# Cross-attention over eight batches, then routed and shared expert feed-forward

A Trainium2 kernel in raw Bass, and a series of changes to it. Each change is traced through the code, then its result is given.

The first phase steps through eight batches of 512 tokens: three normalisations, attention with split high and low operands, and router logits. The second phase runs 24 groups, eight of the shared expert with four token tiles each and sixteen routed experts with five, through gate, up and down products. Weight chunks, 17 per job, pass through six raw buffers and a ring of 22 slots, where ScalarE makes the high half `wh` and Pool the low half `wl`; in a job's last chunk rows 64 to 127 of `wl` hold the high half, and those of `wh` the low half, made by the vector engine. Each engine runs its own program, and counting semaphores such as `s_wh`, `s_wl`, `s_gu`, `s_hh` and `s_hl` order them. Both phases lay their buffers over one SBUF region, so the second phase waits for attention steps before it writes.

## The inputs

The reference program's inputs, by name, type and shape:

~~~text
x: float32 [8, 512, 512]
ctx_1024: float32 [8, 512, 512]
L0_attn_queries: float32 [4, 128, 512]
L0_attn_combiners: float32 [4, 512, 128]
L0_xattn_Wq: float32 [512, 512]
L0_xattn_bq: float32 [512]
L0_xattn_Wk: float32 [512, 512]
L0_xattn_bk: float32 [512]
L0_xattn_Wv: float32 [512, 512]
L0_xattn_bv: float32 [512]
L0_ffn_router_w: float32 [512, 16]
L0_ffn_router_b: float32 [16]
L0_ffn_w_gate: float32 [16, 512, 704]
L0_ffn_w_up: float32 [16, 512, 704]
L0_ffn_w_down: float32 [16, 704, 512]
L0_ffn_sw_gate: float32 [512, 704]
L0_ffn_sw_up: float32 [512, 704]
L0_ffn_sw_down: float32 [704, 512]
~~~

## The kernel

This version passes the check below. Parts that the changes do not touch are left out, as marked.

~~~python
from contextlib import ExitStack
import concourse.bass as bass
from concourse import mybir
F32 = mybir.dt.float32
F32R = mybir.dt.float32r
BF16 = mybir.dt.bfloat16
I32 = mybir.dt.int32
U32 = mybir.dt.uint32
ALU = mybir.AluOpType
ACT = mybir.ActivationFunctionType
AX_X = mybir.AxisListType.X
P = 128
B, S, D = 8, 512, 512
NT = S // P
NC = D // P
H = NC
N = B * S
E, K, F = 16, 2, 704
CAP = -(-5 * N * K // (4 * E))
ET = CAP // P
NSLOT = E * ET
FC = -(-F // P)
FH = F - (FC - 1) * P
GU = 2 * (FC - 1) + 1
WC = GU + FC
PAD = CAP
EPS = 1e-5
SCALE = float(D) ** -0.5
BANKS = 8
ROWS = 98
XS = 3
def three_pass(pe, out, parts, between=()):
    last = None
    todo = []
    for lh, ll, rh, rl in parts:
        todo += [(lh, rh), (lh, rl), (ll, rh)]
    for i, (left, right) in enumerate(todo):
        last = pe.matmul(out, left, right, start=(i == 0), stop=(i == len(todo) - 1))
        if i % 3 == 2 and between:
            between.pop(0)()
    return last
def build(nc, a):
    Y = nc.dram_tensor("tokens_normed", (N + PAD, D), F32, kind="Internal").ap()
    with ExitStack() as ctx:
        def sb(name, shape, dt):
            return ctx.enter_context(nc.sbuf_tensor(name, shape, dt))
        base, _ = nc.bump_sbuf(ROWS * D * 4)
        placed = []
        def at(row, shape, dt=F32):
            placed.append(row)
            return nc.alloc_sbuf_tensor_at(f"buffer{len(placed)}", [P] + shape, dt, offset=base + int(row * D * 4))
        shared = {
# ... lines 53 to 55 left out
            "ps": [ctx.enter_context(nc.psum_tensor(f"ps{i}", [P, 512], F32)) for i in range(BANKS)],
# ... lines 57 to 59 left out
def phase1(nc, ctx, a, Y, shared, at):
# ... lines 61 to 63 left out
    def sb(name, shape, dt):
        return ctx.enter_context(nc.sbuf_tensor(name, shape, dt))
    def sem(name):
        return ctx.enter_context(nc.semaphore(name))
    BANK = {"Y1T": (0, 1, 2, 3), "V": (4, 5, 6, 7), "Y2T": (0, 1, 2, 3), "L": (0,), "Q": (4, 5, 6, 7),
# ... lines 69 to 71 left out
    LAST_BANK = {"Y2T": (5, 6, 7, 4), "L": (4,), "X": (5,), "Z": (4,)}
    def bank_of(step, b, i=0):
        return ps[(LAST_BANK if b == B - 1 and step in LAST_BANK else BANK)[step][i]]
    s_mm = {k: ctx.enter_context(nc.semaphore(f"s_mm_{k}")) for k in BANK}
    s_ev = {k: ctx.enter_context(nc.semaphore(f"s_ev_{k}")) for k in BANK}
    def filled(eng, step, b, i=0):
        eng.wait_ge(s_mm[step], len(BANK[step]) * b + i + 1)
    def drained(eng, step, b, i=0):
        if 0 <= b < B:
            eng.wait_ge(s_ev[step], len(BANK[step]) * b + i + 1)
    WH, WL = at(22, [NC, D], F32R), at(26, [NC, D], F32R)
    VWH, VWL = at(30, [NC, D], F32R), at(34, [NC, D], F32R)
    QT = at(0, [H, H, P])
    CT = at(4, [H, H * P])
# ... lines 86 to 100 left out
    G = at(12, [H * P])
    M = at(13, [H * P])
# ... lines 103 to 155 left out
    def sync(sp):
        def load_x(b):
            if b >= XS:
                sp.wait_ge(s_out, 16 * (b - XS + 1))
            sp.dma_start(x[b % XS][:], a["x"][b].rearrange("(t p) d -> p t d", p=P)).then_inc(s_x[b % XS], 16)
        load_x(0)
        for dst, src in ((bias_col[:, 0:NC], a["bq"].rearrange("(c p) -> p c", p=P)),
                         (bias_col[:, NC:2 * NC], a["bk"].rearrange("(c p) -> p c", p=P)),
                         (bv_all[:], a["bv"].partition_broadcast(P)),
                         (rb_all[:], a["rb"].partition_broadcast(P)),
                         (rw[:], a["rw"].rearrange("(c p) e -> p c e", p=P))):
            with nc.allow_non_contiguous_dma(reason="a few columns of biases"):
                sp.dma_start(dst, src).then_inc(s_small, 16)
        sp.dma_start(prob[:], a["WqT"].rearrange("(c p) n -> p c n", p=P)).then_inc(s_wraw[0], 16)
        sp.dma_start(wk_raw[:], a["WkT"].rearrange("(c p) n -> p c n", p=P)).then_inc(s_wraw[1], 16)
        sp.dma_start(y2[:], a["Wv"].rearrange("(c p) n -> p c n", p=P)).then_inc(s_wraw[2], 16)
        sp.dma_start(CT[:], a["CT"]).then_inc(s_w, 16)
        sp.dma_start(QT[:], a["QT"]).then_inc(s_w, 16)
        load_x(1)
        load_x(2)
        def step(name, b):
            if name == "C":
                if b >= 1:
                    sp.wait_ge(s_cl, NC * b)
                sp.dma_start(craw[:], a["ctxT"][b].rearrange("(c p) k -> p c k", p=P)).then_inc(s_c, 16)
            if name == "PV":
                rows = slice(b * S, (b + 1) * S)
                sp.wait_ge(s_y2, NT * (b + 1))
                sp.wait_ge(s_yout, 16 * b)
                sp.dma_start(Y[rows, :].rearrange("(t p) d -> p t d", p=P), y2[:]).then_inc(s_yout, 16)
                sp.wait_ge(s_base, NT * (b + 1))
                sp.wait_ge(s_out, 16 * b)
                sp.dma_start(out[rows, :].rearrange("(t p) d -> p t d", p=P), x[b % XS][:]).then_inc(s_out, 16)
                if b + XS < B:
                    load_x(b + XS)
        return step
    def gpsimd(pool):
        n_pool = [0]
        def link(ins):
            n_pool[0] += 1
            ins.then_inc(s_pool, 1)
            pool.wait_ge(s_pool, n_pool[0])
        link(pool.memset(ident[:], 0.0))
        pool.affine_select(out=ident[:], in_=ident[:], compare_op=ALU.not_equal, fill=1.0, base=0,
                           pattern=[[-1, P]], channel_multiplier=1).then_inc(s_const, 1)
        link(pool.memset(before[:], 1.0))
        pool.affine_select(out=before[:], in_=before[:], compare_op=ALU.is_gt, fill=0.0, base=0,
                           pattern=[[1, P]], channel_multiplier=-1).then_inc(s_const, 1)
        pool.memset(ones[:], 1.0).then_inc(s_const, 1)
        pool.memset(count[:], 0.0).then_inc(s_const, 1)
        pool.memset(slot_list[:], 0.0).then_inc(s_const, 1)
        pool.memset(magic[:], 0x5F3759E0).then_inc(s_const, 1)
        pool.iota(iota_lo[:], [[1, P]], 0, 0, True).then_inc(s_const, 1)
        pool.iota(iota_e[:], [[1, E]], 0, 0, True).then_inc(s_const, 1)
        pool.iota(token_no[:], [[P, B * NT]], 0, 1, True).then_inc(s_const, 1)
        pool.iota(pad_no[:], [[0, E], [P, ET]], N, 1, True).then_inc(s_const, 1)
        pool.memset(vh[:, 0, :].bitcast(F32), 0.0).then_inc(s_zero, 1)
        pool.wait_ge(s_zero, 1)
        for dst in (Y, out):
            pool.dma_start(dst[N:N + PAD, :].rearrange("(t p) d -> p t d", p=P),
                           vh[:, 0, :].bitcast(F32).unsqueeze(1).to_broadcast([P, PAD // P, D])).then_inc(s_pad, 16)
        pool.wait_ge(s_pad, 32)
        def step(name, b):
            if name == "C":
                if b >= 1:
                    filled(pool, "SC", b - 1, NT - 1)
                for c in range(NC):
                    pool.wait_ge(s_ch, NC * b + c + 1)
                    pool.tensor_tensor(cl[:, c, :], craw[:, c, :], ch[:, c, :].bitcast(F32),
                                       ALU.subtract).then_inc(s_cl, 1)
            if name == "PV":
                for t in range(NT):
                    pool.wait_ge(s_y2, NT * b + t + 1)
                    pool.tensor_tensor(x[b % XS][:, t, :], x[b % XS][:, t, :], y2[:, t, :],
                                       ALU.add).then_inc(s_base, 1)
            if name == "LN1":
                for t in range(NT):
                    pool.wait_ge(s_y1, NT * b + t + 1)
                    pool.tensor_tensor(x[b % XS][:, t, :], x[b % XS][:, t, :], bv_all[:], ALU.add)\
                        .then_inc(s_xb, 1)
        return step
    def scalar(act):
        def copy(dst, src):
            return act.activation(dst, src, ACT.Copy)
        def normalise(k, dst, b, done):
            act.wait_ge(s_stat[k], b + 1)
            for t in range(NT):
                act.activation(dst[:, t, :], x[b % XS][:, t, :], ACT.Identity, bias=shift[k][:, t:t + 1],
                               scale=rstd[k][:, t:t + 1]).then_inc(done, 1)
        def normalise_x2(b):
            if b >= 1:
                act.wait_ge(s_yout, 16 * b)
                act.wait_ge(s_base, NT * b)
                filled(act, "Y2T", b - 1, NC - 1)
            normalise(2, y2, b, s_y2)
        def step(name, b):
            if name == "LN0":
                if b >= 1:
                    filled(act, "Y1T", b - 1, NC - 1)
                    act.wait_ge(s_krow, b)
                normalise(0, y, b, s_y0)
            if name == "T":
                for q in range(H):
                    filled(act, "T", b, q)
                    bank = bank_of("T", b, q)
                    copy(y[:, q, :], bank[:]).then_inc(s_ev["T"], 1)
            if name == "M":
                filled(act, "M", b)
                bank = bank_of("M", b, 0)
                copy(M[:], bank[:]).then_inc(s_ev["M"], 1)
            if name == "LN1":
                filled(act, "M", b)
                normalise(1, y, b, s_y1)
            if name == "LN2" and b == B - 1:
                normalise_x2(b)
            if name == "INIT":
                act.wait_ge(s_wraw[2], 16)
                for c in range(NC):
                    copy(VWH[:, c, :], y2[:, c, :]).then_inc(s_wh, 1)
                for c in range(NC):
                    filled(act, "W", 0, c)
                    bank = bank_of("W", b, c)
                    copy(WH[:, c, :], bank[:]).then_inc(s_whi, 1)
            if name == "Y1T":
                for c in range(NC):
                    filled(act, "Y1T", b, c)
                    bank = bank_of("Y1T", b, c)
                    copy(y1h[:, c, :], bank[:]).then_inc(s_y1h, 1)
            if name == "Y2T":
                for c in range(NC):
                    filled(act, "Y2T", b, c)
                    bank = bank_of("Y2T", b, c)
                    copy(prob[:, c, :], bank[:]).then_inc(s_ev["Y2T"], 1)
            if name == "L":
                act.wait_ge(s_lg, b + 1)
                for t in range(NT):
# ... lines 292 to 299 left out
            if name == "G":
                filled(act, "G", b)
                bank = bank_of("G", b, 0)
                copy(G[:], bank[:]).then_inc(s_ev["G"], 1)
                for c in range(NC):
                    filled(act, "YT", b, c)
                    bank = bank_of("YT", b, c)
                    copy(yT[:, c, :], bank[:]).then_inc(s_ev["YT"], 1)
            if name == "SC":
                for t in range(NT):
# ... lines 310 to 314 left out
            if name == "PT":
                for c in range(NT):
                    filled(act, "PT", b, c)
                    bank = bank_of("PT", b, c)
                    copy(ph[:, c, :], bank[:]).then_inc(s_ph, 1)
            if name == "C":
                act.wait_ge(s_c, 16 * (b + 1))
                if b >= 1:
                    filled(act, "SC", b - 1, NT - 1)
                for c in range(NC):
                    copy(ch[:, c, :], craw[:, c, :]).then_inc(s_ch, 1)
            if name == "V":
                for t in range(NT):
                    filled(act, "V", b, t)
                    bank = bank_of("V", b, t)
                    copy(vh[:, t, :], bank[:]).then_inc(s_vh, 1)
                    if t == 1 and b >= 1:
                        normalise_x2(b - 1)
        return step
    def vector(dve):
        n_dve = [0]
        def link(ins):
            n_dve[0] += 1
            ins.then_inc(s_dve, 1)
            dve.wait_ge(s_dve, n_dve[0])
        def inverse_deviation(k):
            link(dve.tensor_scalar(veps[:], mv[:, :, 1], EPS, None, ALU.add))
            link(dve.tensor_scalar(rstd[k][:].bitcast(I32), veps[:].bitcast(I32), 1, -1,
                                   ALU.logical_shift_right, ALU.bitwise_xor))
            link(dve.tensor_tensor(rstd[k][:].bitcast(I32), rstd[k][:].bitcast(I32), magic[:], ALU.add))
            for _ in range(3):
                link(dve.tensor_tensor(rt[:], rstd[k][:], rstd[k][:], ALU.mult))
                link(dve.scalar_tensor_tensor(rt[:], rt[:], -0.5, veps[:], ALU.mult, ALU.mult))
                link(dve.scalar_tensor_tensor(rstd[k][:], rt[:], 1.5, rstd[k][:], ALU.add, ALU.mult))
        def deviations(k, b, used):
            src = x[b % XS]
            for t in range(NT):
                last = dve.bn_stats(stats[:, t, :], src[:, t, :])
            link(last)
            for t in range(NT):
                last = dve.bn_aggr(mv[:, t, :], stats[:, t, :])
            link(last)
            dve.wait_ge(used, NT * b)
            inverse_deviation(k)
            dve.scalar_tensor_tensor(shift[k][:], mv[:, :, 0], -1.0, rstd[k][:], ALU.mult, ALU.mult)\
                .then_inc(s_stat[k], 1)
        dve.wait_ge(s_const, 10)
        dve.wait_ge(s_small, 16 * 5)
        for c in range(NC):
            last = dve.tensor_copy(M[:, c * P:(c + 1) * P], bias_col[:, NC + c:NC + c + 1].to_broadcast([P, P]))
        last.then_inc(s_bkb, 1)
        def step(name, b):
            if name == "INIT":
                for c in range(NC):
                    dve.wait_ge(s_wh, c + 1)
                    last = dve.tensor_tensor(VWL[:, c, :], y2[:, c, :], VWH[:, c, :].bitcast(F32), ALU.subtract)
                last.then_inc(s_wh, 1)
                for c in range(NC):
                    dve.wait_ge(s_whi, c + 1)
                    filled(dve, "W", 0, c)
                    bank = bank_of("W", b, c)
                    dve.tensor_tensor(WL[:, c, :], bank[:], WH[:, c, :].bitcast(F32), ALU.subtract).then_inc(s_ev["W"], 1)
                filled(dve, "KR", 0)
                bank = bank_of("KR", b, 0)
                dve.tensor_copy(key_row[:], bank[:]).then_inc(s_ev["KR"], 1)
                filled(dve, "QB", 0)
                bank = bank_of("QB", b, 0)
                dve.tensor_copy(qbias[:], bank[:, 0:2 * NC + 1]).then_inc(s_ev["QB"], 1)
                drained(dve, "QB", 0)
            if name == "LN0":
# ... lines 385 to 394 left out
            if name == "V":
                for t in range(NT):
                    dve.wait_ge(s_vh, NT * b + t + 1)
                    bank = bank_of("V", b, t)
                    dve.tensor_tensor(vl[:, t, :], bank[:], vh[:, t, :].bitcast(F32), ALU.subtract)\
                        .then_inc(s_ev["V"], 1)
            if name == "KROW":
                dve.wait_ge(s_y1, NT * (b + 1))
                if b >= 1:
                    filled(dve, "PT", b - 1, NT - 1)
                for t in range(NT):
                    last = dve.tensor_tensor_reduce(krow_products[:, t, :], y[:, t, :], key_row[:], 1.0, 0.0,
                                                    ALU.mult, ALU.add, krow[:, t:t + 1])
                link(last)
                dve.tensor_scalar(krow[:], krow[:], qbias[:, 2 * NC:2 * NC + 1], None, ALU.add)\
                    .then_inc(s_krow, 1)
            if name == "Y1T":
                for c in range(NC):
                    dve.wait_ge(s_y1h, NC * b + c + 1)
                    filled(dve, "Y1T", b, c)
                    bank = bank_of("Y1T", b, c)
                    dve.tensor_tensor(y1l[:, c, :], bank[:], y1h[:, c, :].bitcast(F32), ALU.subtract).then_inc(s_ev["Y1T"], 1)
            if name == "Q":
                for c in range(NC):
# ... lines 419 to 421 left out
                    dve.scalar_tensor_tensor(ql[:, c, :], bank[:], qbias[:, 2 * c:2 * c + 1],
                                                   qh[:, c, :].bitcast(F32), ALU.add, ALU.subtract).then_inc(s_ev["Q"], 1)
            if name == "SC":
                dve.wait_ge(s_krow, b + 1)
                for t in range(NT):
                    filled(dve, "SC", b, t)
# ... lines 428 to 430 left out
                    dve.tensor_scalar(nbias[:, t:t + 1], mr[:, t:t + 1], krow[:, t:t + 1], -SCALE,
                                      ALU.subtract, ALU.mult).then_inc(s_nb, 1)
            if name == "PT":
                for c in range(NT):
                    dve.wait_ge(s_ph, NT * b + c + 1)
                    filled(dve, "PT", b, c)
                    bank = bank_of("PT", b, c)
                    dve.tensor_tensor(pl[:, c, :], bank[:], ph[:, c, :].bitcast(F32), ALU.subtract).then_inc(s_ev["PT"], 1)
            if name == "PV":
                drained(dve, "SC", b, NT - 1)
                link(dve.reciprocal(rinv[:], rsum[:]))
                for t in range(NT):
# ... lines 443 to 445 left out
                    dve.scalar_tensor_tensor(x[b % XS][:, t, :], bank[:], rinv[:, t:t + 1],
                                                   x[b % XS][:, t, :], ALU.mult, ALU.add).then_inc(s_ev["PV"], 1)
            if name == "LN2":
                drained(dve, "PV", b, NT - 1)
                deviations(2, b, s_y2)
            if name == "L":
                filled(dve, "L", b)
                bank = bank_of("L", b, 0)
                dve.tensor_tensor(lg[:], bank[:, 0:NT * E].rearrange("p (t e) -> p t e", e=E),
                                        rb_all[:].unsqueeze(1).to_broadcast([P, NT, E]), ALU.add).then_inc(s_ev["L"], 1)
                drained(dve, "L", b)
                dve.tensor_reduce(lmax[:], lg[:], AX_X, ALU.max, negate=True).then_inc(s_lg, 1)
# ... lines 458 to 530 left out
    def tensor(pe):
        def f32_group(out, pairs):
            for i, (left, right) in enumerate(pairs):
                last = pe.matmul(out, left, right, start=(i == 0), stop=(i == len(pairs) - 1))
            return last
        def transposes(step, b, src, c):
            for t in range(NT):
                last = pe.transpose(bank_of(step, b, c)[:, t * P:(t + 1) * P], src[:, t, c * P:(c + 1) * P],
                                    ident[:])
            last.then_inc(s_mm[step], 1)
        def logit_products(b):
            def product(t, c):
                ins = pe.matmul(bank_of("L", b)[:, t * E:(t + 1) * E], prob[:, c, t * P:(t + 1) * P], rw[:, c, :],
                                start=(c == 0), stop=(c == NC - 1))
                if (t, c) == (NT - 1, NC - 1):
                    ins.then_inc(s_mm["L"], 1)
            return [lambda t=t, c=c: product(t, c) for t in range(NT) for c in range(NC)]
        pe.wait_ge(s_const, 10)
        def step(name, b):
            if name == "INIT":
                pe.wait_ge(s_wraw[0], 16)
                pe.wait_ge(s_wraw[1], 16)
                pe.wait_ge(s_bkb, 1)
                pe.wait_ge(s_small, 16 * 5)
                qb = bank_of("QB", b)
                for c in range(NC):
# ... lines 557 to 567 left out
                last.then_inc(s_mm["KR"], 1)
                last_qb.then_inc(s_mm["QB"], 1)
            if name == "V":
                if b == 0:
                    pe.wait_ge(s_wh, NC + 1)
                pe.wait_ge(s_cl, NC * (b + 1))
                drained(pe, "PV", b - 1, 3)
# ... lines 575 to 594 left out
            if name == "Q":
# ... lines 596 to 600 left out
                for c in range(NC):
# ... lines 602 to 605 left out
                    three_pass(pe, bank_of("Q", b, c)[:], [(WH[:, j, cols], WL[:, j, cols], y1h[:, j, :], y1l[:, j, :])
                                                           for j in range(NC)],
                               logits if c > 0 else []).then_inc(s_mm["Q"], 1)
                while logits:
                    logits.pop(0)()
# ... lines 611 to 676 left out
            if name == "PV":
                drained(pe, "PT", b, NT - 1)
                for t in range(NT):
                    cols = slice(t * P, (t + 1) * P)
                    three_pass(pe, bank_of("PV", b, t)[:], [(ph[:, c, cols], pl[:, c, cols], vh[:, c, :], vl[:, c, :])
                                                            for c in range(NT)]).then_inc(s_mm["PV"], 1)
            if name == "Z":
                drained(pe, "A", b + 2, 0)
# ... lines 685 to 693 left out
def phase2(nc, ctx, a, Y, shared, at, attn):
# ... lines 695 to 697 left out
    RING = 22
    RAW = 6
    TMP = 3
    def sem(name):
        return ctx.enter_context(nc.semaphore(name))
    ps = shared["ps"]
    gate_bank = [ps[0], ps[2]]
    up_bank = [ps[1], ps[3]]
    down_bank = [ps[4], ps[5]]
    x_bank = [ps[6], ps[7]]
    wraw = [at(i, [D]) for i in range(RAW)]
    wh = [at(6 + 2 * i, [D], F32R) for i in range(RING)]
    wl = [at(7 + 2 * i, [D], F32R) for i in range(RING)]
    xn = [at(52, [ET, D]), at(84, [ET, D])]
    xh, xl = at(57, [NC, CAP], F32R), at(62, [NC, CAP], F32R)
    hh, hl = at(68, [FC, CAP], F32R), at(75.5, [FC, CAP], F32R)
    silu = [at(row, [512]) for row in (50, 67, 83)]
    ht = [at(row, [512]) for row in (96, 97, 51)]
    ost = at(89, [ET, D])
    s_raw = [sem(f"t_raw{i}") for i in range(RAW)]
    s_wh, s_wl, s_wlast = sem("t_wh"), sem("t_wl"), sem("t_wlast")
    s_xn = [sem("t_xn0"), sem("t_xn1")]
    s_xg = [sem("t_xg0"), sem("t_xg1")]
    s_xT, s_xh, s_xl = sem("t_xT"), sem("t_xh"), sem("t_xl")
    s_gu, s_silu, s_ht, s_hh, s_hl = sem("t_gu"), sem("t_silu"), sem("t_ht"), sem("t_hh"), sem("t_hl")
    s_down, s_ost = sem("t_down"), sem("t_ost")
    s_add = [sem(f"t_add{i}") for i in range(ET)]
    groups = [(0, g, NT, g == B - 1) for g in range(B)] + [(1 + e, e, ET, True) for e in range(E)]
    NG = len(groups)
    tiles_of = [tiles for _, _, tiles, _ in groups]
    tiles_before = [sum(tiles_of[:g]) for g in range(NG + 1)]
    def cuts(g):
        n = tiles_of[g] * P
        return [(0, n)] if n <= 512 else [(0, n // 2), (n // 2, n // 2)]
# ... lines 732 to 734 left out
    FIRST = 14
# ... lines 736 to 752 left out
    router = {(0, 2): [("Y2T", B - 1)], (0, 3): [("L", B - 1)], (0, 5): [("X", B - 1)],
              (1, 1): [("ONEHOT", B - 1)], (1, 2): [("Z", B - 1)]}
    def ring_slot_free(eng, n):
        if n < 4:
            filled(eng, "A", B - 1, NT - 1)
        elif n < 6:
            eng.wait_ge(attn["s_cl"], NC * B)
        elif n < 8:
            eng.wait_ge(attn["s_out"], 16 * (B - 2))
        elif n < 16:
            filled(eng, "Q", B - 1, NC - 1)
        elif n < 18:
            filled(eng, "Y1T", B - 1, NC - 1)
            eng.wait_ge(attn["s_krow"], B)
        elif n < 20:
            filled(eng, "Z", B - 1)
        else:
            eng.wait_ge(attn["s_out"], 16 * (B - 1))
    def split_after(g, step):
        job, _, _, last = groups[g]
        if g == 0 and step in (0, 1, 2):
            return [FIRST + step]
        if g == 1 and step == 3:
            return list(range(FIRST + 3, RING))
        if not last:
            return []
        done = range(GU, WC) if step == "down" else range(2 * step, min(2 * step + 2, GU))
        return [job * WC + i + RING for i in done if job * WC + i + RING < n_chunks]
    def wait_lo(eng, n):
        if n % WC == WC - 1:
            eng.wait_ge(s_wlast, n // WC + 1)
        else:
            eng.wait_ge(s_wl, n - n // WC + 1)
    def wait_last_use(eng, n):
        job, i = divmod(n, WC)
        g = B - 1 + job
        if i < GU:
            eng.wait_ge(s_gu, unit_no[(g, i // 2, len(cuts(g)) - 1)] + 1)
        else:
            eng.wait_ge(s_down, tiles_before[g + 1])
    def adds_of(g, t):
        return sum(tiles > t for tiles in tiles_of[:g])
    def rows_of(c):
        return P if c < FC - 1 else FH
    def tail(g):
        after = tiles_of[g + 1] if g + 1 < NG else 0
        for t in range(max(tiles_of[g], after)):
            if t < after:
                yield "x", g + 1, t
            if t < tiles_of[g]:
                yield "down", g, t
    def sync(sp):
        step = attn["sync"](sp)
        def load_tokens(g):
            if g >= 2:
                sp.wait_ge(s_xT, tiles_before[g - 1])
            sp.dma_start(xn[g % 2][:, 0:NT, :], Y[g * S:(g + 1) * S, :].rearrange("(t p) d -> p t d", p=P))\
              .then_inc(s_xn[g % 2], 16)
        def load_weights(n):
            if n >= RAW:
                wait_lo(sp, n - RAW)
            elif n == 0:
                filled(sp, "M", B - 1)
            job, i = divmod(n, WC)
            sp.dma_start(wraw[n % RAW][:], a["wts"][job, :, i * D:(i + 1) * D]).then_inc(s_raw[n % RAW], 16)
        for name, b in order:
            if name == "WEIGHTS":
                for n in range(*b):
                    load_weights(n)
            elif name == "LOAD":
                filled(sp, "SC", B - 1, NT - 1)
                sp.wait_ge(attn["s_yout"], 16)
                load_tokens(0)
            elif name != "TOKENS":
                step(name, b)
        for n in range(FIRST, RING):
            load_weights(n)
        sp.wait_ge(attn["s_yout"], 16 * B)
        sp.wait_ge(attn["s_base"], NT * B)
        filled(sp, "L", B - 1)
        for g in range(1, B):
            load_tokens(g)
        for n in range(RING, n_chunks):
            load_weights(n)
        sp.wait_ge(attn["s_out"], 16 * B)
    def gpsimd(pool):
        step = attn["gpsimd"](pool)
        def split(n):
            if n % WC == WC - 1:
                return
            pool.wait_ge(s_wh, n + 1)
            pool.tensor_tensor(wl[n % RING][:], wraw[n % RAW][:], wh[n % RING][:].bitcast(F32),
                               ALU.subtract).then_inc(s_wl, 1)
        def slots(e, t):
            return bass.IndirectOffsetOnAxis(ap=slot_index[:, e * ET + t:e * ET + t + 1], axis=0)
        def gather(g):
            pool.wait_ge(s_xT, tiles_before[g - 1])
            for t in range(ET):
                pool.indirect_dma_start(xn[g % 2][:, t, :], None, Y[:, :], slots(groups[g][1], t),
                                        bounds_check=N + PAD - 1).then_inc(s_xg[g % 2], 16)
        for name, b in order:
            if name == "WEIGHTS":
                for n in range(*b):
                    split(n)
            elif name not in ("LOAD", "TOKENS"):
                step(name, b)
        for g, (job, part, tiles, last) in enumerate(groups):
            if g + 1 < NG and groups[g + 1][0] > 0:
                if g + 1 == B:
                    pool.wait_ge(attn["s_yout"], 16 * B)
                    pool.wait_ge(attn["s_index"], 1)
                gather(g + 1)
            for c in range(FC):
                for n in split_after(g, c):
                    split(n)
            for t in range(tiles):
                pool.wait_ge(s_ost, tiles_before[g] + t + 1)
                if job == 0:
                    pool.wait_ge(attn["s_out"], 16 * (part + 1))
                    pool.dma_start(out[part * S + t * P:part * S + (t + 1) * P, :], ost[:, t, :],
                                   accum_op=ALU.add).then_inc(s_add[t], 16)
                    continue
                if t == 0:
                    for i in range(ET):
                        pool.wait_ge(s_add[i], 16 * adds_of(g, i))
                pool.indirect_dma_start(out[:, :], slots(part, t), ost[:, t, :], None,
                                        bounds_check=N + PAD - 1, compute_op=ALU.add).then_inc(s_add[t], 16)
            for n in split_after(g, "down"):
                split(n)
        for i in range(ET):
            pool.wait_ge(s_add[i], 16 * adds_of(NG, i))
    def scalar(act):
        step = attn["scalar"](act)
        def copy(dst, src):
            return act.activation(dst, src, ACT.Copy)
        def split(n):
            act.wait_ge(s_raw[n % RAW], 16 * (n // RAW + 1))
            if n >= RING:
                wait_last_use(act, n - RING)
            else:
                ring_slot_free(act, n)
            if n % WC == WC - 1:
                copy(wl[n % RING][FH:P], wraw[n % RAW][FH:P])
                copy(wh[n % RING][0:FH], wraw[n % RAW][0:FH]).then_inc(s_wh, 1)
            else:
                copy(wh[n % RING][:], wraw[n % RAW][:]).then_inc(s_wh, 1)
        def x_hi(g, t):
            n = tiles_before[g] + t
            act.wait_ge(s_xT, n + 1)
            copy(xh[:, :, t * P:(t + 1) * P], x_bank[n % 2][:].rearrange("p (c n) -> p c n", c=NC))\
                .then_inc(s_xh, 1)
        def h_hi(u):
            g, c, j = units[u]
            first, n = cuts(g)[j]
            act.wait_ge(s_ht, u + 1)
            if c == FC - 1:
                copy(hh[FH:P, c, first:first + n], ht[u % TMP][0:FH, 0:n])
            copy(hh[0:rows_of(c), c, first:first + n], ht[u % TMP][0:rows_of(c), 0:n]).then_inc(s_hh, 1)
        for name, b in order:
            if name == "WEIGHTS":
                for n in range(*b):
                    split(n)
            elif name == "TOKENS":
# ... lines 916 to 920 left out
        for g in range(NG):
            for c in range(FC):
                for j, (first, n) in enumerate(cuts(g)):
                    u = unit_no[(g, c, j)]
                    if u >= TMP:
                        act.wait_ge(s_ht, u - TMP + 1)
                    act.wait_ge(s_gu, u + 1)
                    bank = gate_bank[u % 2] if c < FC - 1 else up_bank[u % 2]
# ... lines 929 to 945 left out
    def vector(dve):
        step = attn["vector"](dve)
        def x_lo(g, t):
            n = tiles_before[g] + t
            dve.wait_ge(s_xh, n + 1)
            cols = slice(t * P, (t + 1) * P)
            dve.tensor_tensor(xl[:, :, cols], x_bank[n % 2][:].rearrange("p (c n) -> p c n", c=NC),
                              xh[:, :, cols].bitcast(F32), ALU.subtract).then_inc(s_xl, 1)
        def h_lo(u):
            g, c, j = units[u]
            first, n = cuts(g)[j]
            rows = rows_of(c)
            dve.wait_ge(s_hh, u + 1)
            dve.tensor_tensor(hl[0:rows, c, first:first + n], ht[u % TMP][0:rows, 0:n],
                              hh[0:rows, c, first:first + n].bitcast(F32), ALU.subtract).then_inc(s_hl, 1)
        for name, b in order:
            if name == "TOKENS":
                for t in range(NT):
                    x_lo(0, t)
            elif name not in ("LOAD", "WEIGHTS"):
                step(name, b)
        for g, (job, part, _, _) in enumerate(groups):
            for c in range(FC):
                for j, (first, n) in enumerate(cuts(g)):
                    u = unit_no[(g, c, j)]
                    if u >= TMP:
                        dve.wait_ge(s_hl, u - TMP + 1)
                    dve.wait_ge(s_silu, u + 1)
                    rows = slice(0, P) if c < FC - 1 else slice(FH, 2 * FH)
                    dve.tensor_tensor(ht[u % TMP][0:rows_of(c), 0:n], up_bank[u % 2][rows, 0:n],
                                      silu[u % TMP][0:rows_of(c), 0:n], ALU.mult).then_inc(s_ht, 1)
                    if u > unit_no[(g, 0, 0)]:
                        h_lo(u - 1)
                    for name, b in router.get((g, c), []):
                        step(name, b)
                if (g, c) == (0, FC - 2) or (g >= B and c == 1):
                    m = job * WC + WC - 1
                    dve.wait_ge(s_wh, m + 1)
                    dve.tensor_tensor(wh[m % RING][FH:P], wraw[m % RAW][FH:P], wl[m % RING][FH:P].bitcast(F32),
                                      ALU.subtract).then_inc(s_wlast, 1)
            h_lo(u)
            for what, gx, t in tail(g):
                if what == "x":
                    x_lo(gx, t)
                    continue
                n = tiles_before[g] + t
# ... lines 992 to 996 left out
                if job == 0:
                    dve.tensor_copy(ost[:, t, :], down_bank[n % 2][:]).then_inc(s_ost, 1)
                else:
                    gate = NSLOT + part * ET + t
                    dve.tensor_scalar(ost[:, t, :], down_bank[n % 2][:], slot_list[:, gate:gate + 1], None,
                                      ALU.mult).then_inc(s_ost, 1)
    def tensor(pe):
        step = attn["tensor"](pe)
        def transpose_tile(g, t):
# ... lines 1006 to 1014 left out
            for c in range(NC):
                ins = pe.transpose(x_bank[n % 2][:, c * P:(c + 1) * P], xn[g % 2][:, t, c * P:(c + 1) * P],
                                   ident[:])
            ins.then_inc(s_xT, 1)
        for name, b in order:
            if name == "TOKENS":
# ... lines 1021 to 1024 left out
        for g, (job, _, tiles, _) in enumerate(groups):
            base = job * WC
            pe.wait_ge(s_xl, tiles_before[g + 1])
            for c in range(FC):
                for j, (first, n) in enumerate(cuts(g)):
                    u = unit_no[(g, c, j)]
                    if u >= 2:
                        pe.wait_ge(s_ht, u - 1)
                    else:
                        drained(pe, "PV", B - 1, 2 * u)
                    cols = slice(first, first + n)
                    chunks = ([(gate_bank, 2 * c)] if c < FC - 1 else []) + [(up_bank, min(2 * c + 1, GU - 1))]
                    for bank, i in chunks:
                        m = base + i
                        wait_lo(pe, m)
                        ins = three_pass(pe, bank[u % 2][:, 0:n], [
                            (wh[m % RING][:, d * P:(d + 1) * P], wl[m % RING][:, d * P:(d + 1) * P],
                             xh[:, d, cols], xl[:, d, cols]) for d in range(NC)])
                    ins.then_inc(s_gu, 1)
                    if (g, c) == (1, 2):
                        pe.wait_ge(s_ost, 3)
                    for name, b in router.get((g, c), []):
                        step(name, b)
            for what, gx, t in tail(g):
                if what == "x":
                    transpose_tile(gx, t)
                    continue
                n = tiles_before[g] + t
                if n >= 2:
                    pe.wait_ge(s_ost, n - 1)
                if n == 1:
                    drained(pe, "X", B - 1)
                if n == NT:
                    drained(pe, "Z", B - 1)
                cols = slice(t * P, (t + 1) * P)
                for c in range(FC):
                    m = base + GU + c
                    if t == 0:
                        wait_lo(pe, m)
                        pe.wait_ge(s_hl, unit_no[(g, c, len(cuts(g)) - 1)] + 1)
                    passes = [(hh, wh), (hh, wl), (hl, wh)] if c < FC - 1 else [(hh, wh), (hl, wh)]
                    for i, (left, right) in enumerate(passes):
                        rows = slice(0, FH) if c == FC - 1 and i == 1 else slice(0, P)
                        ins = pe.matmul(down_bank[n % 2][:], left[rows, c, cols], right[m % RING][rows],
                                        start=(c == 0 and i == 0), stop=(c == FC - 1 and i == 1))
                ins.then_inc(s_down, 1)
    block = ctx.enter_context(nc.Block())
    block.sync(sync)
    block.gpsimd(gpsimd)
    block.scalar(scalar)
    block.vector(vector)
    block.tensor(tensor)
def kernel(x, ctx_1024, L0_attn_queries, L0_attn_combiners, L0_xattn_Wq, L0_xattn_bq, L0_xattn_Wk, L0_xattn_bk,
# ... lines 1078 to 1082 left out
    def chunks(gate, up, down):
        j = gate.shape[0]
        full = (FC - 1) * P
        g = gate.reshape(j, NC, P, F)
        u = up.reshape(j, NC, P, F)
        pairs = np.stack([g[..., :full].reshape(j, NC, P, FC - 1, P), u[..., :full].reshape(j, NC, P, FC - 1, P)], 4)
        pairs = pairs.transpose(0, 2, 3, 4, 1, 5).reshape(j, P, (GU - 1) * D)
        mixed = np.concatenate([g[..., full:], u[..., full:]], 3).transpose(0, 2, 1, 3).reshape(j, P, D)
        d = np.concatenate([down, down[:, F - FH:]], 1).reshape(j, FC, P, D).transpose(0, 2, 1, 3)
        return np.concatenate([pairs, mixed, d.reshape(j, P, FC * D)], 2)
    q = np.asarray(L0_attn_queries).reshape(H, P, H, P)
    c = np.asarray(L0_attn_combiners).reshape(H, H, P, P)
    gate, up, down, sgate, sup, sdown = (np.asarray(w) for w in (
        L0_ffn_w_gate, L0_ffn_w_up, L0_ffn_w_down, L0_ffn_sw_gate, L0_ffn_sw_up, L0_ffn_sw_down))
    arrays = {
        "x": np.asarray(x),
        "ctxT": np.ascontiguousarray(np.asarray(ctx_1024).transpose(0, 2, 1)),
        "QT": np.ascontiguousarray(q.transpose(3, 0, 2, 1)),
        "CT": np.ascontiguousarray(c.transpose(2, 1, 0, 3)).reshape(P, H, H * P),
        "WqT": np.ascontiguousarray(np.asarray(L0_xattn_Wq).T),
# ... lines 1103 to 1109 left out
    args = {k: nc.dram_tensor(f"in_{k}", v.shape, F32, kind="ExternalInput").ap() for k, v in arrays.items()}
    args["out"] = nc.dram_tensor("out_tokens", (N + PAD, D), F32, kind="ExternalOutput").ap()
# ... lines 1112 to 1115 left out
~~~

## The check

Each version is built for the chip and then run in the instruction-level simulator with its race detector on. The run must end, and the outputs must be finite and agree with the reference within bounds. A version can fail by a data race (a PSUM bank conflict among them), a semaphore race, a deadlock, NaN or inf, wrong values, a read of memory that it has not written, or a refusal by the build. The simulator fills memory that was never written with NaN and refuses most reads of bytes that still belong to an earlier tile.

## Change 1, to the kernel above

~~~diff
--- before.py
+++ after.py
@@ -710,7 +710,7 @@
     wl = [at(7 + 2 * i, [D], F32R) for i in range(RING)]
     xn = [at(52, [ET, D]), at(84, [ET, D])]
     xh, xl = at(57, [NC, CAP], F32R), at(62, [NC, CAP], F32R)
-    hh, hl = at(68, [FC, CAP], F32R), at(75.5, [FC, CAP], F32R)
+    hh, hl = at(68, [FC, CAP], F32R), at(75.5, [FC - 1, CAP], F32R)
     silu = [at(row, [512]) for row in (50, 67, 83)]
     ht = [at(row, [512]) for row in (96, 97, 51)]
     ost = at(89, [ET, D])
@@ -810,7 +810,7 @@
               .then_inc(s_xn[g % 2], 16)
         def load_weights(n):
             if n >= RAW:
-                wait_lo(sp, n - RAW)
+                sp.wait_ge(s_wl, n - RAW + 1)
             elif n == 0:
                 filled(sp, "M", B - 1)
             job, i = divmod(n, WC)
@@ -838,8 +838,6 @@
     def gpsimd(pool):
         step = attn["gpsimd"](pool)
         def split(n):
-            if n % WC == WC - 1:
-                return
             pool.wait_ge(s_wh, n + 1)
             pool.tensor_tensor(wl[n % RING][:], wraw[n % RAW][:], wh[n % RING][:].bitcast(F32),
                                ALU.subtract).then_inc(s_wl, 1)
@@ -891,11 +889,7 @@
                 wait_last_use(act, n - RING)
             else:
                 ring_slot_free(act, n)
-            if n % WC == WC - 1:
-                copy(wl[n % RING][FH:P], wraw[n % RAW][FH:P])
-                copy(wh[n % RING][0:FH], wraw[n % RAW][0:FH]).then_inc(s_wh, 1)
-            else:
-                copy(wh[n % RING][:], wraw[n % RAW][:]).then_inc(s_wh, 1)
+            copy(wh[n % RING][:], wraw[n % RAW][:]).then_inc(s_wh, 1)
         def x_hi(g, t):
             n = tiles_before[g] + t
             act.wait_ge(s_xT, n + 1)
@@ -905,8 +899,6 @@
             g, c, j = units[u]
             first, n = cuts(g)[j]
             act.wait_ge(s_ht, u + 1)
-            if c == FC - 1:
-                copy(hh[FH:P, c, first:first + n], ht[u % TMP][0:FH, 0:n])
             copy(hh[0:rows_of(c), c, first:first + n], ht[u % TMP][0:rows_of(c), 0:n]).then_inc(s_hh, 1)
         for name, b in order:
             if name == "WEIGHTS":
@@ -955,8 +947,9 @@
             g, c, j = units[u]
             first, n = cuts(g)[j]
             rows = rows_of(c)
+            lo = hl[:, c] if c < FC - 1 else hh[FH:P, c]
             dve.wait_ge(s_hh, u + 1)
-            dve.tensor_tensor(hl[0:rows, c, first:first + n], ht[u % TMP][0:rows, 0:n],
+            dve.tensor_tensor(lo[:, first:first + n], ht[u % TMP][0:rows, 0:n],
                               hh[0:rows, c, first:first + n].bitcast(F32), ALU.subtract).then_inc(s_hl, 1)
         for name, b in order:
             if name == "TOKENS":
@@ -978,11 +971,6 @@
                         h_lo(u - 1)
                     for name, b in router.get((g, c), []):
                         step(name, b)
-                if (g, c) == (0, FC - 2) or (g >= B and c == 1):
-                    m = job * WC + WC - 1
-                    dve.wait_ge(s_wh, m + 1)
-                    dve.tensor_tensor(wh[m % RING][FH:P], wraw[m % RAW][FH:P], wl[m % RING][FH:P].bitcast(F32),
-                                      ALU.subtract).then_inc(s_wlast, 1)
             h_lo(u)
             for what, gx, t in tail(g):
                 if what == "x":
@@ -1036,7 +1024,7 @@
                     chunks = ([(gate_bank, 2 * c)] if c < FC - 1 else []) + [(up_bank, min(2 * c + 1, GU - 1))]
                     for bank, i in chunks:
                         m = base + i
-                        wait_lo(pe, m)
+                        pe.wait_ge(s_wl, m + 1)
                         ins = three_pass(pe, bank[u % 2][:, 0:n], [
                             (wh[m % RING][:, d * P:(d + 1) * P], wl[m % RING][:, d * P:(d + 1) * P],
                              xh[:, d, cols], xl[:, d, cols]) for d in range(NC)])
@@ -1060,13 +1048,16 @@
                 for c in range(FC):
                     m = base + GU + c
                     if t == 0:
-                        wait_lo(pe, m)
+                        pe.wait_ge(s_wl, m + 1)
                         pe.wait_ge(s_hl, unit_no[(g, c, len(cuts(g)) - 1)] + 1)
-                    passes = [(hh, wh), (hh, wl), (hl, wh)] if c < FC - 1 else [(hh, wh), (hl, wh)]
+                    wh_c, wl_c = wh[m % RING], wl[m % RING]
+                    if c < FC - 1:
+                        passes = [(hh[:, c, cols], wh_c[:]), (hh[:, c, cols], wl_c[:]), (hl[:, c, cols], wh_c[:])]
+                    else:
+                        passes = [(hh[:, c, cols], wh_c[:]), (hh[0:FH, c, cols], wl_c[0:FH])]
                     for i, (left, right) in enumerate(passes):
-                        rows = slice(0, FH) if c == FC - 1 and i == 1 else slice(0, P)
-                        ins = pe.matmul(down_bank[n % 2][:], left[rows, c, cols], right[m % RING][rows],
-                                        start=(c == 0 and i == 0), stop=(c == FC - 1 and i == 1))
+                        ins = pe.matmul(down_bank[n % 2][:], left, right, start=(c == 0 and i == 0),
+                                        stop=(c == FC - 1 and i == len(passes) - 1))
                 ins.then_inc(s_down, 1)
     block = ctx.enter_context(nc.Block())
     block.sync(sync)
~~~

The low half of the last chunk's hidden values moves from `hl` into `hh[FH:P]`, written by `h_lo`, and Pool's `split` now makes `wl` for every chunk, with all waits on `s_wl`. Two things are to be checked: whether `hh[FH:P]` is rewritten only after the previous group's down products have read it, and whether `s_wl` at n + 1 means that chunk n is split.

For `c == FC - 1`, `rows_of(c)` is 64, and `h_lo` writes `hh[FH:P, c]` behind `dve.wait_ge(s_hh, u + 1)`. `h_hi` gives that count after `s_ht`, the `ht` product waits on `s_silu`, and ScalarE's loop on `act.wait_ge(s_gu, u + 1)`. PE issues group g's down products in `tail(g)`, ahead of every unit of g + 1. The Trainium skill's page "TensorE: Matmul & The Clock Gate" states that matmuls complete in program order, so that `s_gu` count follows the old reads. The new reads wait on `s_hl`.

Pool's `split` adds one to `s_wl` for every chunk. `split_after` lists 14, 15, 16 in group 0, 17 to 21 in group 1 and 22 upward from group 7. By the Trainium skill's "GPSIMD Engine Reference" each core finishes its share of one instruction before the next, so n + 1 counts include chunk n. Chunk 16 needs 17; Pool splits it before its first `s_ost` wait, so PE's wait in group 0 closes no circle.

Verdict: it passes the check.

Result: the version passed the check.

## Change 2, on top of change 1

This one passes the check and is taken as given; a later change starts from it.

~~~diff
--- before.py
+++ after.py
@@ -715,7 +715,7 @@
     ht = [at(row, [512]) for row in (96, 97, 51)]
     ost = at(89, [ET, D])
     s_raw = [sem(f"t_raw{i}") for i in range(RAW)]
-    s_wh, s_wl, s_wlast = sem("t_wh"), sem("t_wl"), sem("t_wlast")
+    s_wh, s_wl = sem("t_wh"), sem("t_wl")
     s_xn = [sem("t_xn0"), sem("t_xn1")]
     s_xg = [sem("t_xg0"), sem("t_xg1")]
     s_xT, s_xh, s_xl = sem("t_xT"), sem("t_xh"), sem("t_xl")
@@ -778,11 +778,6 @@
             return []
         done = range(GU, WC) if step == "down" else range(2 * step, min(2 * step + 2, GU))
         return [job * WC + i + RING for i in done if job * WC + i + RING < n_chunks]
-    def wait_lo(eng, n):
-        if n % WC == WC - 1:
-            eng.wait_ge(s_wlast, n // WC + 1)
-        else:
-            eng.wait_ge(s_wl, n - n // WC + 1)
     def wait_last_use(eng, n):
         job, i = divmod(n, WC)
         g = B - 1 + job
~~~

## Change 3, on top of change 2

~~~diff
--- before.py
+++ after.py
@@ -884,7 +884,11 @@
                 wait_last_use(act, n - RING)
             else:
                 ring_slot_free(act, n)
-            copy(wh[n % RING][:], wraw[n % RAW][:]).then_inc(s_wh, 1)
+            if n % WC == WC - 1:
+                copy(wl[n % RING][FH:P], wraw[n % RAW][FH:P])
+                copy(wh[n % RING][0:FH], wraw[n % RAW][0:FH]).then_inc(s_wh, 1)
+            else:
+                copy(wh[n % RING][:], wraw[n % RAW][:]).then_inc(s_wh, 1)
         def x_hi(g, t):
             n = tiles_before[g] + t
             act.wait_ge(s_xT, n + 1)
@@ -894,6 +898,8 @@
             g, c, j = units[u]
             first, n = cuts(g)[j]
             act.wait_ge(s_ht, u + 1)
+            if c == FC - 1:
+                copy(hh[FH:P, c, first:first + n], ht[u % TMP][0:FH, 0:n])
             copy(hh[0:rows_of(c), c, first:first + n], ht[u % TMP][0:rows_of(c), 0:n]).then_inc(s_hh, 1)
         for name, b in order:
             if name == "WEIGHTS":
~~~

For a job's last chunk, ScalarE's `split` copies rows `FH:P` into `wl` and only rows `0:FH` into `wh`, and `h_hi` also copies `ht` into `hh[FH:P]`. Two things are to be checked: whether `wh[FH:P]` holds that chunk's weights when Pool's `split` and the down products read it, and whether `hh[FH:P]` holds the low part when the down products read it.

Chunk 16 is the first with `n % WC == WC - 1`. Its slot `wh[16]` lies at row 38, bytes that attention used first: `ring_slot_free` waits there for `Y1T` and `s_krow`. ScalarE now writes `wl[16][FH:P]` and `wh[16][0:FH]`, then brings `s_wh` to 17. In the version it starts from, ScalarE's copy is the only write of `wh`, so rows 64 to 127 of this slot receive nothing.

Pool, released by `pool.wait_ge(s_wh, n + 1)`, reads `wh[n % RING][:]`, all 128 rows. The upper 64 still belong to the attention buffer, and the read is refused in group 0. PE's product with `wh_c[:]` would read the same stale rows, so a chip would compute wrong values as well.

`h_hi` copies `ht` into `hh[FH:P]` and then issues the copy that counts `s_hh`. ScalarE's queue is strict FIFO by the Trainium skill's "PSUM — Partial Sum Buffer". `h_lo` waits for that count and overwrites `hh[FH:P]` with the low part, and PE waits on `s_hl`. This place holds.

Verdict: it reads memory that it has not written, or goes out of bounds.

Result: the version read memory that it had not written, or went out of bounds.

~~~text
RuntimeError: Attempt to read data for sbuf tensor buffer59_107 (id: 122) accessed memory that's potentially conflicting with
  - buffer12_60 (line 51, 
~~~

## Change 4, to the kernel above

~~~diff
--- before.py
+++ after.py
@@ -838,11 +838,14 @@
     def gpsimd(pool):
         step = attn["gpsimd"](pool)
         def split(n):
+            pool.wait_ge(s_wh, n + 1)
+            hi, lo, rows = wh[n % RING], wl[n % RING], slice(0, P)
             if n % WC == WC - 1:
-                return
-            pool.wait_ge(s_wh, n + 1)
-            pool.tensor_tensor(wl[n % RING][:], wraw[n % RAW][:], wh[n % RING][:].bitcast(F32),
-                               ALU.subtract).then_inc(s_wl, 1)
+                hi, lo, rows = lo, hi, slice(FH, P)
+                pool.wait_ge(s_wl, n)
+            pool.tensor_tensor(lo[rows], wraw[n % RAW][rows], hi[rows].bitcast(F32), ALU.subtract).then_inc(s_wl, 1)
+            if n % WC == WC - 1:
+                pool.wait_ge(s_wl, n + 1)
         def slots(e, t):
             return bass.IndirectOffsetOnAxis(ap=slot_index[:, e * ET + t:e * ET + t + 1], axis=0)
         def gather(g):
~~~

Pool's `split` now also handles each job's last chunk, subtracting `wl` from `wraw` into `wh[FH:P]` and incrementing `s_wl`. Two things are to be checked: whether `s_wl` at the count `wait_lo` asks for means that chunk n is split, and whether Pool's write of `wh[FH:P]` is ordered against the vector engine's write there and the readers behind `s_wlast`.

`wait_lo` asks `s_wl` for `n - n // WC + 1`, a count that leaves out each job's last chunk, while Pool now counts that chunk too. Chunk 15 asks for 16, which is right. Chunk 17 asks for 17, and the 17th increment belongs to chunk 16, so for later chunks this count is too low. Their readers come later: PE uses chunk 17 in group 8, and SP's load 23 stands behind load 22, which waits on `s_wlast`.

Chunk 16 is met first. ScalarE brings `s_wh` to 17; Pool then writes `wh[16][FH:P]`. The vector engine, at `(g, c) == (0, FC - 2)`, waits for this chunk on `dve.wait_ge(s_wh, m + 1)`, also 17, and writes the same 64 rows.

PE's waits up to there ask for chunks up to 9, SP's load of chunk 16 for chunk 10, and Pool's attention steps precede its split of chunk 14. Pool's closing `pool.wait_ge(s_wl, n + 1)` holds Pool alone. The two writes are unordered, and readers behind `s_wlast` follow only the vector engine's.

Verdict: it fails with a data race.

Result: the version failed with a data race.

~~~text
RaceCondition: Single-core race (core 0)
WRITE(buffer59_107) without proper synchronization with prior op WRITE(buffer59_107) which is Pool instruction #133, but this WRITE is only synchronized with Pool instructions through #130.
Prior Instruction I-1086 :  PL TensorTensor wait:S[t_wl]>=16 out=[dt.float32r@buffer59_107_set+32768:[[512, 64], [1, 512]]] in=[dt.float32@buffer41_89_set+32768:[[512, 64], [1, 512]], dt.float32@buffer81_129_set+32768:[[512, 64], [1, 512]]] op=AluOpType.subtract  update:S[t_wl]++1
Current Instruction I-8051 : DVE TensorTensor wait:S[t_wh]>=17 out=[dt.float32r@buffer59_107_set+32768:[[512, 64], [1, 512]]] in=[dt.float32@buffer41_89_set+32768:[[512, 64], [1, 512]], dt.float32@buffer81_129_set+32768:[[512, 64], [1, 512]]] op=AluOpType.subtract  update:S[t_wlast]++1
~~~
